# A change to a kernel

A Trainium2 kernel in raw Bass. Each change is traced through the code before it is run; then its result is given, and at the end why.

## The inputs

From the reference program:

~~~python
kernel_name = 'mk_vit_tower_d1_tok_img1024_r4_9f3988'
~~~

The reference program's inputs, by name, type and shape:

~~~text
x: float32 [4, 512, 256, 4]
L0_tok_weight: float32 [256, 4]
L0_tok_weighted_sum: float32 [256, 256]
L0_attn_W_qkv: float32 [256, 768]
L0_attn_b_qkv: float32 [768]
L0_attn_W_proj: float32 [256, 256]
L0_attn_b_proj: float32 [256]
L0_ffn_Wr: float32 [256, 8]
L0_ffn_br: float32 [8]
L0_ffn_W1: float32 [8, 256, 1024]
L0_ffn_b1: float32 [8, 1024]
L0_ffn_W2: float32 [8, 1024, 256]
L0_ffn_b2: float32 [8, 256]
~~~

## The kernel

This version passes the check below. Parts that the changes do not touch are left out, as marked.

~~~python
import math
from contextlib import ExitStack
import concourse.bass as bass
from concourse import mybir
F32 = mybir.dt.float32
F32R = mybir.dt.float32r
BF16 = mybir.dt.bfloat16
U32 = mybir.dt.uint32
ALU = mybir.AluOpType
ACT = mybir.ActivationFunctionType
AX = mybir.AxisListType
P = 128
NB, T, C = 4, 512, 256
XD = 4
NT = T // P
CH = C // P
H, D = 16, 16
NG, GH = 4, 4
N = NB * T
E, CAP, HID = 8, 512, 1024
# ... lines 21 to 30 left out
NA = NG * NT * GH
NU = NG * 2 * GH
LEAD = 26
MIDDLE = 16
def slopes():
    start = 2.0 ** (-(2.0 ** -(math.log2(H) - 3)))
    return [start * start**i for i in range(H)]
class Signal:
    def __init__(self, semaphore, per, by=1):
        self.sem, self.per, self.by = semaphore, per, by
        self.credit = per * by
    def at(self, batch, event):
        assert -self.per <= event < self.per
        return batch * self.credit + (self.credit + self.by * (event + 1))
def embedding_steps(first, last):
    order = ["turn_x 0 new", "turn_ln 1 old", "turn_x 1 new", "embed 0 new", "qk 0 old", "turn_x 2 new",
             "embed 1 new", "norm 0 new", "qk 1 old", "store 0 old", "turn_x 3 new", "qk 2 old", "store 1 old",
             "embed 2 new", "norm 1 new", "qk 3 old", "store 2 old", "value 0 old", "norm 2 new", "embed 3 new",
             "store 3 old", "value 1 old", "turn_ln 0 new", "norm 3 new"]
    steps = []
    for step in order:
        what, n, batch = step.split()
        if not (first if batch == "old" else last):
            steps.append((what, int(n), int(batch == "new")))
        if last and what in ("qk", "value"):
            steps += [("max", len([s for s in steps if s[0] == "max"]) + i, 0) for i in range(3 if what == "qk" else 2)]
    return steps
def attention_steps(batch, start, end, first, last):
    steps = []
    after = {5: ("turn_y", 0), 6: ("turn_y", 1), 7: ("project", 0), 8: ("project", 1), 13: ("route", 0),
             15: ("rank", 0)}
    before = {8: ("stats", 0), 9: ("stats", 1), 10: ("norm", 0), 11: ("turn_rows", 0), 12: ("turn_rows", 1)}
    between = {10: ("norm", 1), 14: ("pick", 0)}
    ahead = {16: ("load", 0), 18: ("load", 1), 17: ("copy_v", 0), 20: ("copy_v", 1), 24: ("load", 2),
             28: ("copy_v", 2)}
    own = {1: ("load", 3), 5: ("copy_v", 3)}
    for u in range(start, end):
        if u in ahead and not last:
            steps.append((*ahead[u], batch + 1))
        if u in own and not first:
            steps.append((*own[u], batch))
        g, whose = (u // 8 - 1, batch) if u >= 8 else (u // 8 - 1 + NG, batch - 1)
        begun = u >= 8 or not first
        if u % 8 == 4 and begun:
            steps.append(("heads_out", g, whose))
        maxima = [("max", a, batch) if a < NA else ("max", a - NA, batch + 1)
                  for a in (LEAD + 2 * u, LEAD + 2 * u + 1) if a < NA or not last]
        if u in before and not first:
            steps.append((*before[u], batch - 1))
        steps += maxima[:1]
        if u in between and not first:
            steps.append((*between[u], batch - 1))
        steps += [("scores", u, batch)] + maxima[1:]
        if u % 8 == 3:
            if u // 8 + 1 < NG:
# ... lines 86 to 95 stand in the diff
            steps.append((*after[u], batch - 1))
        if u == 14 and not first:
            steps.append(("choose", 0, batch - 1))
    return steps
def attention_begin():
    steps = [("copy_v", 0, 0), ("rows", 0, 0)] + [("max", a, 0) for a in range(16, LEAD)]
    steps += [("copy_v", g, 0) for g in range(1, NG)]
    return steps + attention_steps(0, 0, MIDDLE, first=True, last=False)
def attention_round(batch):
    return (attention_steps(batch, MIDDLE, NU, first=False, last=False)
            + attention_steps(batch + 1, 0, MIDDLE, first=False, last=False))
# ... lines 107 to 113 stand in the diff
               ("choose", 0, last), ("rank", 0, last)])
def split_product(pe, out, left, right, start, stop):
    pe.matmul(out, left[0], right[0], start=start, stop=False)
    pe.matmul(out, left[0], right[1], start=False, stop=False)
    return pe.matmul(out, left[1], right[0], start=False, stop=stop)
def tower(nc, x, tok_weight, tok_sum, w_qkv, b_qkv, w_proj, b_proj, w_router, b_router, w1, b1, w2, b2,
          identity, earlier, relative, relative_block, stack_rows, q_scale, expert_numbers, token_numbers,
          empty_numbers, out):
    slope = slopes()
    x_tiles = x.rearrange("b (t p) i d -> (b t) p (i d)", p=P)
    out_tiles = out.rearrange("(n p) c -> n p c", p=P)
    with ExitStack() as whole:
        def sb(name, shape, dt, scope=whole):
            return scope.enter_context(nc.sbuf_tensor(name, shape, dt))
        def two(name, shape, dt, scope=whole):
            return [sb(f"{name}{i}", shape, dt, scope) for i in range(2)]
        def sem(name):
            return whole.enter_context(nc.semaphore(name))
        def signal(name, per, by=1):
            return Signal(sem(name), per, by)
        slots = nc.dram_tensor("slots", [E * CAP, ROW], F32, kind="Internal").ap()
        parts = nc.dram_tensor("parts", [NB, 2, 2, H * D, T], F32, kind="Internal").ap()
        bank = [whole.enter_context(nc.psum_tensor(f"bank{i}", [P, 512], F32)) for i in range(8)]
        idle = sem("idle")
        scattered = sem("scattered")
        ident = sb("ident", [P, P], F32)
        b1T = sb("b1T", [P, E * KH], F32)
        x_tiles_in = sb("x_tiles_in", [P, 2, C * XD], F32)
        h_and_ln = sb("h_and_ln", [P, 2, NT, C], F32)
        w1_raw = x_tiles_in.rearrange("p i n -> p (i n)").rearrange("p (c n) -> p c n", c=CH)
        w2_raw = h_and_ln.rearrange("p i t c -> p (i t) c")
        q_stack = sb("q_stack", [P, NG, GH, T], F32R)
        quarter = q_stack.rearrange("p g h t -> p g (h t)")
        w1_first = [quarter[:, i, :].rearrange("p (c n) -> p c n", c=CH) for i in range(2)]
        w2_first = [quarter[:, 2 + i, :].rearrange("p (k n) -> p k n", n=C) for i in range(2)]
        tokens = whole.enter_context(ExitStack())
        def tk(name, shape, dt):
            return sb(name, shape, dt, tokens)
        masked = [tk(f"masked{i}", [P, T], BF16) for i in range(3)]
        top_score = [tk(f"top_score{i}", [P, NT, GH], F32) for i in range(2)]
        empty = tk("empty", [P, NS, ROW], F32)
        wproj = tk("wproj", [P, CH, C], F32)
        wr = tk("wr", [P, CH, E], F32)
        br_all = tk("br_all", [P, E], F32)
        before = tk("before", [P, P], BF16)
        ones = tk("ones", [P, P], BF16)
        ident16 = tk("ident16", [P, P], BF16)
        rel = tk("rel", [P, 2 * T - P], F32)
        rel_block = tk("rel_block", [P, P], BF16)
        numbers = tk("numbers", [P, E], F32)
        token_id = tk("token_id", [P, NT], F32)
        power = tk("power", [P, 1], F32)
        run = tk("run", [P, E], BF16)
        k_stack = tk("k_stack", [P, NG, GH, T], F32R)
        residual = tk("residual", [P, NB * NT, C], F32)
# ... lines 169 to 171 left out
        stack_loaded = [signal(f"stack_loaded{g}", 1, 16 * 8) for g in range(NG)]
# ... lines 173 to 176 left out
        def load_stacks(sp, b, g):
            for which, stack, order in ((0, q_stack, Q_PARTS), (1, k_stack, K_PARTS)):
                for i, part in enumerate(order):
                    src = parts[b, which, part, g * GH * D:(g + 1) * GH * D, :]
                    sp.dma_start(stack[i * D:(i + 1) * D, g, :, :].bitcast(F32),
                                 src.rearrange("(h d) t -> d h t", d=D)).then_inc(stack_loaded[g].sem, 16)
        def max_products(pe, b, n, k, since):
            g, t, hd = n // 16, n % 16 // GH, n % GH
            if n % 16 == 0:
                pe.wait_ge(stack_loaded[g].sem, stack_loaded[g].at(b, 0))
            pe.wait_ge(s_done.sem, s_done.at(b, n - since))
            pe.matmul(psS[k % 3][:, :], q_stack[0:MROW, g, hd, t * P:(t + 1) * P],
                      k_stack[0:MROW, g, hd, :], start=True, stop=True).then_inc(s_full.sem, 1)
        def max_of_tile(dve, b, n, k):
            g, t, hd = n // 16, n % 16 // GH, n % GH
            dve.wait_ge(s_full.sem, s_full.at(b, n))
            dve.sem_inc(idle, 1)
            first = T - P - t * P
            dve.tensor_tensor_reduce(masked[k % 3][:, :], psS[k % 3][:, :], rel[:, first:first + T],
                                     1.0, LOWEST, ALU.add, ALU.max,
                                     top_score[g % 2][:, t, hd:hd + 1]).then_inc(s_done.sem, 1)
# ... lines 198 to 211 left out
        with ExitStack() as embedding:
# ... lines 213 to 218 left out
            rows32 = em("rows32", [8, 2, T], F32)
# ... lines 220 to 236 left out
            lnT = two("lnT", [P, CH, T], F32R, embedding)
            qk_raw = em("qk_raw", [P, 2, T], F32)
            wtok32 = qk_raw[:, 0, :].rearrange("p (c n) -> p c n", c=CH)
            qk_part = two("qk_part", [P, 2, T], F32R, embedding)
# ... lines 241 to 294 left out
            def rounds(engine, body, then=lambda: None):
                body(-1, embedding_steps(first=True, last=False))
                then()
                with engine.Fori(0, NB - 1) as b:
                    body(b, embedding_steps(first=False, last=False))
                body(NB - 1, embedding_steps(first=False, last=True))
            with nc.Block() as block:
                @block.sync
                def _(sp):
# ... lines 304 to 322 left out
                    for g in range(NG):
# ... lines 324 to 361 left out
                def _(pe):
# ... lines 363 to 371 left out
                    def body(b, steps):
                        for what, n, new in steps:
                            e = b + new
                            if what == "turn_x":
                                pe.wait_ge(x_loaded[n % 2].sem, x_loaded[n % 2].at(e, n // 2))
                                xv = x_tile[n % 2].rearrange("p (i d) -> p i d", d=XD)
                                for half in range(2):
                                    pe.wait_ge(xt_done.sem, xt_done.at(e, 2 * n + half - 2))
                                    for k in range(4 * half, 4 * half + 4):
                                        d, ih = k // CH, k % CH
                                        last = pe.transpose(bank_x[half][:, (k % 4) * P:(k % 4 + 1) * P],
# ... lines 383 to 433 left out
                def _(act):
# ... lines 435 to 440 left out
                    def constant_rows():
                        act.wait_ge(later_loaded, 16 * len(later_loads))
                        for half, stack in ((0, q_stack), (1, k_stack)):
                            act.wait_ge(cleared[half], 1)
                            act.dma_start(stack[SPLIT:SPLIT + ALIBI, :, :, :].rearrange("p g h t -> p (g h) t")
                                          .bitcast(F32),
                                          rows32[0:ALIBI, half, :].unsqueeze(1).to_broadcast([ALIBI, H, T])
                                          ).then_inc(rows_placed, 16)
                            act.dma_start(stack[MROW:P, :, :, :].rearrange("p g h t -> p (g h) t").bitcast(F32),
                                          rows32[ALIBI:ALIBI + 2, half, :].unsqueeze(1).to_broadcast([2, H, T])
                                          ).then_inc(rows_placed, 16)
                    def body(b, steps):
                        for what, n, new in steps:
                            e = b + new
                            if what == "turn_x":
                                act.wait_ge(em_full.sem, em_full.at(e, n - 2))
                                for half in range(2):
                                    act.wait_ge(xt_full.sem, xt_full.at(e, 2 * n + half))
                                    act.activation(xT[n % 2][0][:, 4 * half:4 * half + 4, :],
                                                   bank_x[half][:, :].rearrange("p (k n) -> p k n", n=P),
# ... lines 461 to 488 left out
                def _(dve):
# ... lines 490 to 518 left out
                    def body(b, steps):
                        for what, n, new in steps:
                            e = b + new
                            if what == "turn_x":
                                for half in range(2):
                                    dve.wait_ge(xt_high.sem, xt_high.at(e, 2 * n + half))
                                    dve.tensor_tensor(xT[n % 2][1][:, 4 * half:4 * half + 4, :],
                                                      bank_x[half][:, :].rearrange("p (k n) -> p k n", n=P),
                                                      xT[n % 2][0][:, 4 * half:4 * half + 4, :],
# ... lines 528 to 541 left out
                                dve.wait_ge(rstd_ready.sem, rstd_ready.at(e, n))
                                dve.tensor_scalar(ln[:, n, :], h[:, n, :], moments[:, n, 0:1], rstd[:, n:n + 1],
                                                  ALU.subtract, ALU.mult).then_inc(ln_ready.sem, 1)
                            elif what == "turn_ln":
                                dve.wait_ge(lt_high.sem, lt_high.at(e, n))
                                dve.tensor_tensor(lnT[1][:, :, 2 * n * P:2 * (n + 1) * P],
                                                  bank_l.rearrange("p (c n) -> p c n", c=CH),
                                                  lnT[0][:, :, 2 * n * P:2 * (n + 1) * P],
                                                  ALU.subtract).then_inc(lt_done.sem, 1)
                            elif what == "max":
                                max_of_tile(dve, 0, n, n)
                            elif what == "value":
                                dve.wait_ge(v_full.sem, v_full.at(b, n))
                                dve.tensor_tensor(v_all[:, bass.ds(b * NT + 2 * n, 2), :],
                                                  bank_v.rearrange("p (t c) -> p t c", c=C),
                                                  bv_all[:, :].unsqueeze(1).to_broadcast([P, 2, C]),
                                                  ALU.add).then_inc(v_done.sem, 1)
                    rounds(dve, body, constants_and_qkv)
                    dve.wait_ge(turned, 2)
                    dve.tensor_copy(b1T[:, :], bank_v[:, 0:E * KH])
        v_aug = tk("v_aug", [P, NT, H, 2 * D], F32)
        m_raw = tk("m_raw", [GH, T], F32)
        m_rows = tk("m_rows", [GH, 2, T], F32R)
        probs = [tk(f"probs{i}", [P, GH, 2, T], F32) for i in range(2)]
        heads_t = tk("heads_t", [P, T], F32)
        denom = tk("denom", [P, NT, GH], F32)
        y = tk("y", [P, NT, C], F32)
        yT = tk("yT", [P, CH, T], F32)
        stats = tk("stats2", [P, NT, 6], F32)
        moments = tk("moments2", [P, NT, 2], F32)
        var_eps = tk("var_eps2", [P, NT], F32)
        rstd = tk("rstd2", [P, NT], F32)
        shift = tk("shift", [P, NT], F32)
        minus_shift = tk("minus_shift", [P, NT], F32)
        h = tk("h2", [P, NT, C], F32)
        rows = tk("rows", [P, NT, ROW], F32)
        rowsT = tk("rowsT", [P, CH, T], F32)
        logits = tk("logits", [P, NT, E], F32)
        top8 = tk("top8", [P, NT, 8], F32)
        top_at = tk("top_at", [P, NT, 8], U32)
        top_expert = tk("top_expert", [P, NT, 8], F32)
        hot = [tk(f"hot{i}", [P, NT, E], F32) for i in range(2)]
        sel = tk("sel", [P, NT, E], BF16)
        sel_sum = tk("sel_sum", [P, E], F32)
        gap = tk("gap", [P, NT], F32)
        gap_exp = tk("gap_exp", [P, NT], F32)
        gap_sum = tk("gap_sum", [P, NT], F32)
        picked = [tk(f"picked{i}", [P, NT, E], F32) for i in range(2)]
        rank = tk("rank", [P, 2, NT], F32)
        dropped = tk("dropped", [P, 2, NT], F32)
        slot = tk("slot", [P, 2, NT], F32)
        slot_at = tk("slot_at", [P, 2, NT], U32)
        v_cleared = sem("v_cleared")
        v_copied = signal("v_copied", NG)
        p_full, p_done = signal("p_full", 2 * NU), signal("p_done", 2 * NU)
        rows_turned = signal("rows_turned", NG)
# ... lines 598 to 604 stand in the diff
        y_ready = signal("y_ready", NG)
        y_turned, y_out = signal("y_turned", CH), signal("y_out", CH)
        projected = signal("projected", 2)
        h_ready = signal("h_ready", 2)
        h_stored = [signal(f"h_stored{i}", 1, 16) for i in range(2)]
        moments_ready = signal("moments_ready2", 2)
        var_ready, rstd_ready = signal("var_ready2", 2), signal("rstd_ready2", 2)
        shift_half, shift_ready = signal("shift_half", 2), signal("shift_ready", 2)
        row_ready = signal("row_ready", NT)
        stats_done = signal("stats_done2", NT)
        r_turned, r_out = signal("r_turned", CH), signal("r_out", CH)
        routed, logits_ready = signal("routed", 1), signal("logits_ready", 1)
        VEC = 11
        vec = signal("vec", VEC)
        sel_ready = signal("sel_ready", 1)
        gap_ready, gap_done = signal("gap_ready", 1), signal("gap_done", 1)
        ranked, ranks_out = signal("ranked", 1), signal("ranks_out", 1)
        slot_ready = signal("slot_ready", 1)
        psO, psP, psM = bank[3], bank[4:7], bank[7]
        def numbered(steps):
            counts = {}
            for what, n, b in steps:
                yield what, n, b, counts.get(what, 0)
                counts[what] = counts.get(what, 0) + 1
        def since(k):
            return 3 if k >= 3 else 1
        def rounds2(engine, body):
            body(attention_begin())
            with engine.Fori(0, NB - 1) as b:
                body(attention_round(b))
            body(attention_end())
        with nc.Block() as block:
            @block.sync
            def _(sp):
                for s in [m_loaded, *h_stored, w_loaded]:
                    sp.sem_inc(s.sem, s.credit)
                load_weights(sp, 0, 0)
                def body(steps):
                    for what, n, b, _ in numbered(steps):
                        if what == "load":
                            sp.wait_ge(p_full.sem, p_full.at(b, 16 * n + 15 - 2 * NU))
                            sp.sem_inc(idle, 1)
                            load_stacks(sp, b, n)
                        elif what == "rows":
                            sp.wait_ge(m_split.sem, m_split.at(b, n))
                            for hd in range(GH):
                                sp.dma_start(q_stack[MROW:MROW + 2, n, hd, :].bitcast(F32),
                                             m_rows[hd:hd + 1, :, :].bitcast(F32)).then_inc(m_loaded.sem, 16)
                        elif what == "project":
                            sp.wait_ge(h_ready.sem, h_ready.at(b, n))
                            sp.sem_inc(idle, 1)
                            sp.dma_start(out_tiles[bass.ds(b * NT + 2 * n, 2)].rearrange("n p c -> p n c"),
                                         h[:, 2 * n:2 * n + 2, :]).then_inc(h_stored[n].sem, 16)
                rounds2(sp, body)
                sp.wait_ge(w_split.sem, w_split.at(0, 0))
                load_weights(sp, 0, 1)
                for stored in h_stored:
                    sp.wait_ge(stored.sem, stored.at(NB - 1, 0))
            @block.tensor
            def _(pe):
                for s in (p_full, rows_turned, values_done, heads_turned, y_turned, projected, r_turned,
                          routed, ranked):
                    pe.sem_inc(s.sem, s.credit)
                last_use = [(ranks_out, 0, -1)]
                def psM_after(done, b, event):
                    signal_, batch_, event_ = last_use[0]
                    pe.wait_ge(signal_.sem, signal_.at(batch_, event_))
                    last_use[0] = (done, b, event)
                def body(steps):
                    for what, n, b, k in numbered(steps):
                        if what == "max":
                            max_products(pe, b, n, k, since(k))
                        elif what == "rows":
                            pe.wait_ge(s_done.sem, s_done.at(b, 16 * n + 15))
                            psM_after(rows_out, b, n)
                            for t in range(NT):
                                last = pe.transpose(psM[0:GH, t * P:(t + 1) * P], top_score[n % 2][:, t, :],
                                                    ident[:, :])
                            last.then_inc(rows_turned.sem, 1)
                        elif what == "scores":
                            g, half, hd = n // 8, n % 8 // GH, n % GH
                            if n % 8 == 0:
                                pe.wait_ge(m_loaded.sem, m_loaded.at(b, g))
                            for i in range(2):
                                s, out_bank = 2 * half + i, psP[(2 * k + i) % 3]
# ... lines 690 to 710 stand in the diff
                            psM_after(y_ready, b, n)
                            for t in range(NT):
                                last = pe.transpose(psM[:, t * P:(t + 1) * P], heads_t[:, t * P:(t + 1) * P],
                                                    ident[:, :])
                            last.then_inc(heads_turned.sem, 1)
                        elif what == "turn_y":
                            pe.wait_ge(y_ready.sem, y_ready.at(b, NG - 1))
                            psM_after(y_out, b, n)
                            for t in range(NT):
                                last = pe.transpose(psM[:, t * P:(t + 1) * P], y[:, t, n * P:(n + 1) * P],
                                                    ident[:, :])
                            last.then_inc(y_turned.sem, 1)
                        elif what == "project":
                            pe.wait_ge(y_out.sem, y_out.at(b, CH - 1))
                            psM_after(h_ready, b, n)
                            for t in (2 * n, 2 * n + 1):
                                for c in range(CH):
                                    last = pe.matmul(psM[:, (t % 2) * C:(t % 2 + 1) * C],
                                                     yT[:, c, t * P:(t + 1) * P], wproj[:, c, :],
                                                     start=(c == 0), stop=(c == CH - 1))
                            last.then_inc(projected.sem, 1)
                        elif what == "turn_rows":
                            psM_after(r_out, b, n)
                            for t in range(NT):
                                if n == 0:
                                    pe.wait_ge(row_ready.sem, row_ready.at(b, t))
                                last = pe.transpose(psM[:, t * P:(t + 1) * P], rows[:, t, n * P:(n + 1) * P],
                                                    ident[:, :])
                            last.then_inc(r_turned.sem, 1)
                        elif what == "route":
                            pe.wait_ge(r_out.sem, r_out.at(b, CH - 1))
                            psM_after(logits_ready, b, 0)
                            for t in range(NT):
                                for c in range(CH):
                                    last = pe.matmul(psM[:, t * E:(t + 1) * E], rowsT[:, c, t * P:(t + 1) * P],
                                                     wr[:, c, :], start=(c == 0), stop=(c == CH - 1))
                            last.then_inc(routed.sem, 1)
                        elif what == "rank":
                            pe.wait_ge(sel_ready.sem, sel_ready.at(b, 0))
                            psM_after(ranks_out, b, 0)
                            for t in range(NT):
                                o = psM[:, t * E:(t + 1) * E]
                                pe.matmul(o, before[:, :], sel[:, t, :], start=True, stop=False)
                                for t0 in range(t):
                                    pe.matmul(o, ones[:, :], sel[:, t0, :], start=False, stop=False)
                                last = pe.matmul(o, ones[:, :], run[:, :], start=False, stop=True)
                            last.then_inc(ranked.sem, 1)
                rounds2(pe, body)
            @block.scalar
            def _(act):
                for s in (p_done, rows_out, heads_out, y_out, row_ready, r_out, gap_done):
                    act.sem_inc(s.sem, s.credit)
                def body(steps):
                    for what, n, b, k in numbered(steps):
                        if what == "rows":
                            act.wait_ge(rows_turned.sem, rows_turned.at(b, n))
                            act.wait_ge(m_loaded.sem, m_loaded.at(b, n - 1))
                            act.activation(m_rows[:, 0, :], psM[0:GH, :], ACT.Copy)
                            act.activation(m_raw[:, :], psM[0:GH, :], ACT.Copy).then_inc(rows_out.sem, 1)
# ... lines 770 to 782 stand in the diff
                            act.wait_ge(y_turned.sem, y_turned.at(b, n))
                            act.activation(yT[:, n, :], psM[:, :], ACT.Copy).then_inc(y_out.sem, 1)
                        elif what == "norm":
                            if n == 0:
                                act.wait_ge(scattered, b * (2 * NT * 16) + 16)
                            act.wait_ge(shift_ready.sem, shift_ready.at(b, n))
                            for t in (2 * n, 2 * n + 1):
                                act.activation(rows[:, t, 0:C], h[:, t, :], ACT.Identity, bias=minus_shift[:, t:t + 1],
                                               scale=rstd[:, t:t + 1]).then_inc(row_ready.sem, 1)
                        elif what == "turn_rows":
                            act.wait_ge(r_turned.sem, r_turned.at(b, n))
                            act.activation(rowsT[:, n, :], psM[:, :], ACT.Copy).then_inc(r_out.sem, 1)
                        elif what == "rank":
                            act.wait_ge(gap_ready.sem, gap_ready.at(b, 0))
                            act.activation(gap_exp[:, :], gap[:, :], ACT.Exp).then_inc(gap_done.sem, 1)
                rounds2(act, body)
            @block.vector
            def _(dve):
                for s in (w_high, denom_ready, y_ready, h_ready, moments_ready, logits_ready, vec, sel_ready,
                          gap_ready, ranks_out, slot_ready, stats_done):
                    dve.sem_inc(s.sem, s.credit)
                dve.memset(v_aug[:, :, :, D:2 * D], 0.0).then_inc(v_cleared, 1)
                dve.wait_ge(v_cleared, 1)
                dve.memset(v_aug[:, :, :, D:D + 1], 1.0).then_inc(v_cleared, 1)
                def route(b, settle):
                    dve.wait_ge(routed.sem, routed.at(b, 0))
                    dve.tensor_tensor(logits[:, :, :], psM[:, 0:NT * E].rearrange("p (t e) -> p t e", e=E),
                                      br_all[:, :].unsqueeze(1).to_broadcast([P, NT, E]),
                                      ALU.add).then_inc(logits_ready.sem, 1)
                    dve.wait_ge(logits_ready.sem, logits_ready.at(b, 0))
                    dve.sem_inc(idle, 1)
                    for t in range(NT):
                        last = dve.max(top8[:, t, :], logits[:, t, :])
                    settle(last)
                def pick(settle):
                    dve.sem_inc(idle, 1)
                    for t in range(NT):
                        last = dve.max_index(top_at[:, t, :], top8[:, t, :], logits[:, t, :])
                    settle(last)
                    settle(dve.tensor_copy(top_expert[:, :, :], top_at[:, :, :]))
                def choose(b, settle):
                    for i in range(2):
                        last = dve.tensor_tensor(hot[i][:, :, :], numbers[:, :].unsqueeze(1).to_broadcast([P, NT, E]),
                                                 top_expert[:, :, i:i + 1].to_broadcast([P, NT, E]), ALU.is_equal)
                    settle(last)
                    dve.tensor_tensor(sel[:, :, :], hot[0][:, :, :], hot[1][:, :, :],
                                      ALU.add).then_inc(sel_ready.sem, 1)
                    dve.tensor_tensor(gap[:, :], top8[:, :, 1], top8[:, :, 0], ALU.subtract).then_inc(gap_ready.sem, 1)
                    dve.tensor_copy(rows[:, :, FIRST], top_expert[:, :, 0])
                    settle(dve.tensor_copy(rows[:, :, :].bitcast(U32)[:, :, TOKEN], token_id[:, :]))
                    dve.tensor_scalar(token_id[:, :], token_id[:, :], float(T), None, ALU.add)
                def place(b, settle):
                    dve.wait_ge(gap_done.sem, gap_done.at(b, 0))
                    settle(dve.tensor_scalar(gap_sum[:, :], gap_exp[:, :], 1.0, None, ALU.add))
                    settle(dve.reciprocal(rows[:, :, GATE1], gap_sum[:, :]))
                    dve.tensor_tensor(rows[:, :, GATE2], rows[:, :, GATE1], gap_exp[:, :], ALU.mult)
# ... lines 839 to 855 left out
                def body(steps):
                    own = [0]
                    for what, n, b, k in numbered(steps):
                        def settle(instruction):
                            instruction.then_inc(vec.sem, 1)
                            dve.wait_ge(vec.sem, vec.at(b, own[0]))
                            own[0] += 1
                        if what == "max":
                            if n % 16 == 0:
                                dve.wait_ge(rows_turned.sem, rows_turned.at(b, n // 16 - 2))
                                dve.sem_inc(idle, 1)
                            max_of_tile(dve, b, n, k)
                        elif what == "weights" and n == 0:
                            dve.wait_ge(p_full.sem, p_full.at(NB - 1, 2 * NU - 1))
                            high_weights(dve, 0, 0, w1_first, w2_first)
                        elif what == "heads":
                            dve.wait_ge(heads_turned.sem, heads_turned.at(b, n))
                            o = psM[:, :].rearrange("p (t h d) -> p t h d", t=NT, h=GH)
                            dve.reciprocal(denom[:, :, :], o[:, :, :, D]).then_inc(denom_ready.sem, 1)
                            dve.wait_ge(denom_ready.sem, denom_ready.at(b, n))
                            if n == 0:
                                dve.wait_ge(y_turned.sem, y_turned.at(b, -1))
                            dve.tensor_tensor(
                                y[:, :, n * GH * D:(n + 1) * GH * D].rearrange("p t (h d) -> p t h d", d=D),
                                o[:, :, :, 0:D], denom[:, :, :].unsqueeze(3).to_broadcast([P, NT, GH, D]),
                                ALU.mult).then_inc(y_ready.sem, 1)
                        elif what == "project":
                            dve.wait_ge(h_stored[n].sem, h_stored[n].at(b, -1))
                            dve.wait_ge(projected.sem, projected.at(b, n))
                            dve.tensor_tensor(h[:, 2 * n:2 * n + 2, :], psM[:, :].rearrange("p (t c) -> p t c", c=C),
                                              residual[:, bass.ds(b * NT + 2 * n, 2), :],
                                              ALU.add).then_inc(h_ready.sem, 1)
                        elif what == "stats":
                            dve.wait_ge(h_ready.sem, h_ready.at(b, n))
                            dve.sem_inc(idle, 1)
                            for t in (2 * n, 2 * n + 1):
                                dve.bn_stats(stats[:, t, :], h[:, t, :]).then_inc(stats_done.sem, 1)
                            for t in (2 * n, 2 * n + 1):
                                dve.wait_ge(stats_done.sem, stats_done.at(b, t))
                                dve.sem_inc(idle, 1)
                                last = dve.bn_aggr(moments[:, t, :], stats[:, t, :])
                            last.then_inc(moments_ready.sem, 1)
                        elif what == "route":
                            own[0] = 0
                            route(b, settle)
                        elif what == "pick":
                            pick(settle)
                        elif what == "choose":
                            choose(b, settle)
                        elif what == "rank":
                            place(b, settle)
                            assert own[0] == VEC - 1, own[0]
                rounds2(dve, body)
            @block.gpsimd
            def _(pool):
                for s in (w_split, v_copied, m_split, var_ready, rstd_ready, shift_half, shift_ready):
                    pool.sem_inc(s.sem, s.credit)
                pool.wait_ge(v_cleared, 2)
# ... lines 914 to 920 stand in the diff
                                v_all[:, bass.ds(b * NT, NT), n * GH * D:(n + 1) * GH * D]
                                .rearrange("p t (h d) -> p t h d", d=D)).then_inc(v_copied.sem, 1)
                        elif what == "rows":
                            pool.wait_ge(rows_out.sem, rows_out.at(b, n))
                            pool.wait_ge(m_loaded.sem, m_loaded.at(b, n - 1))
                            pool.tensor_tensor(m_rows[:, 1, :], m_raw[:, :], m_rows[:, 0, :],
                                               ALU.subtract).then_inc(m_split.sem, 1)
                        elif what == "weights":
                            if n == 0:
                                low_weights_1(pool, 0, 0, w1_first)
                            else:
                                low_weights_2(pool, w2_first)
                        elif what == "stats":
                            pool.wait_ge(moments_ready.sem, moments_ready.at(b, n))
                            pool.sem_inc(idle, 1)
                            pool.tensor_scalar(var_eps[:, 2 * n:2 * n + 2], moments[:, 2 * n:2 * n + 2, 1], EPS, None,
                                               ALU.add).then_inc(var_ready.sem, 1)
                            pool.wait_ge(var_ready.sem, var_ready.at(b, n))
                            pool.tensor_tensor(rstd[:, 2 * n:2 * n + 2], var_eps[:, 2 * n:2 * n + 2],
                                               power[:, :].to_broadcast([P, 2]), ALU.pow).then_inc(rstd_ready.sem, 1)
                            pool.wait_ge(rstd_ready.sem, rstd_ready.at(b, n))
                            pool.tensor_tensor(shift[:, 2 * n:2 * n + 2], moments[:, 2 * n:2 * n + 2, 0],
                                               rstd[:, 2 * n:2 * n + 2], ALU.mult).then_inc(shift_half.sem, 1)
                            pool.wait_ge(shift_half.sem, shift_half.at(b, n))
                            pool.sem_inc(idle, 1)
                            pool.tensor_scalar(minus_shift[:, 2 * n:2 * n + 2], shift[:, 2 * n:2 * n + 2], -1.0, None,
                                               ALU.mult).then_inc(shift_ready.sem, 1)
                        elif what == "rank":
                            pool.wait_ge(slot_ready.sem, slot_ready.at(b, 0))
                            pool.sem_inc(idle, 1)
                            for i in range(2):
                                for t in range(NT):
                                    pool.indirect_dma_start(
                                        out=slots[:, :],
                                        out_offset=bass.IndirectOffsetOnAxis(ap=slot_at[:, i, t:t + 1], axis=0),
                                        in_=rows[:, t, :], in_offset=None, bounds_check=E * CAP - 1,
                                        oob_is_err=False).then_inc(scattered, 16)
                rounds2(pool, body)
                pool.wait_ge(scattered, (1 + NB * 2 * NT) * 16)
        tokens.close()
        NP = E // 2
        w1_part = [w1_first, [t[:, :, :] for t in two("w1_part", [P, CH, HID], F32R)]]
        w2_part = [w2_first, [t[:, :, :] for t in two("w2_part", [P, KH, C], F32R)]]
        b2_all = two("b2_all", [P, C], F32)
        taken = two("taken", [P, NS, ROW], F32)
        takenT = [two(f"takenT{i}_", [P, CH, CAP], F32R) for i in range(2)]
        act_raw = two("act_raw", [P, CAP], F32)
        hidden = two("hidden", [P, KH, CAP], F32R)
        given = two("given", [P, NS, C], F32)
        number = sb("number", [P, 1], F32)
        gate_parts = two("gate_parts", [P, NS], F32)
        gate = two("gate", [P, NS], F32)
        number_ready = sem("number_ready")
        b2_loaded = [signal(f"b2_loaded{i}", 1, 16) for i in range(2)]
        taken_loaded = [signal(f"taken_loaded{i}", 1, 16) for i in range(2)]
# ... lines 976 to 1160 left out
def constants():
    import numpy as np
    f = np.float32
    p, t = np.arange(P)[:, None], np.arange(T)
# ... lines 1165 to 1168 left out
    column = np.arange(2 * T - P)[None, :] - (T - P)
    heads = 8 * np.arange(2)[None, :] + p // D
    return {
# ... lines 1172 to 1176 left out
        "q_scale": (D**-0.5 / np.array(slopes(), f)[heads]).astype(f),
# ... lines 1178 to 1181 left out
def kernel(**inputs):
# ... lines 1183 to 1187 left out
    for name, a in [*((k, inputs[k]) for k in _INS), *constants().items()]:
        a = _np.ascontiguousarray(a)
        arrays[f"in_{name}_dram"] = a
        args.append(nc.dram_tensor(f"in_{name}_dram", a.shape, mybir.dt.from_np(a.dtype), kind="ExternalInput").ap())
    args.append(nc.dram_tensor("out_0_dram", (N + CAP, C), F32, kind="ExternalOutput").ap())
    tower(nc, *args)
    r = _run(nc, [arrays], core_ids=[0])
    return _np.asarray(r.results[0]["out_0_dram"])[:N].reshape(NB, T, C)
~~~

## The check

Each version is built for the chip and then run in the instruction-level simulator with its race detector on. The run must end, and the outputs must be finite and agree with the reference within bounds. A version can fail by a data race, a semaphore race, a deadlock, NaN or inf, wrong values, a read of memory that it has not written, or a refusal by the build. The simulator fills memory that was never written with NaN and refuses most reads of bytes that still belong to an earlier tile.

## Change 1, to the kernel above

~~~diff
--- before.py
+++ after.py
@@ -86,10 +86,10 @@
                 steps.append(("rows", u // 8 + 1, batch))
             elif not last:
                 steps.append(("rows", 0, batch + 1))
-        if u >= 4:
-            steps.append(("values", u - 4, batch))
-        elif not first:
-            steps.append(("values", u - 4 + NU, batch - 1))
+        if u % 2 and u > 4:
+            steps.append(("values", (u - 5) // 2, batch))
+        elif u % 2 and not first:
+            steps.append(("values", (u - 5) // 2 + 4 * NG, batch - 1))
         if u % 8 == 4 and begun:
             steps.append(("heads", g, whose))
         if u in after and not first:
@@ -107,7 +107,7 @@
 def attention_end():
     last = NB - 1
     return (attention_steps(last, MIDDLE, NU, first=False, last=True) + [("weights", 0, 0)]
-            + [("values", n, last) for n in range(NU - 4, NU)] + [("heads_out", NG - 1, last), ("heads", NG - 1, last),
+            + [("values", 4 * NG - 2, last), ("values", 4 * NG - 1, last), ("heads_out", NG - 1, last), ("heads", NG - 1, last),
                ("turn_y", 0, last), ("turn_y", 1, last), ("project", 0, last), ("project", 1, last),
                ("stats", 0, last), ("stats", 1, last), ("weights", 1, 0), ("norm", 0, last), ("norm", 1, last),
                ("turn_rows", 0, last), ("turn_rows", 1, last), ("route", 0, last), ("pick", 0, last),
@@ -598,7 +598,7 @@
         rows_out = signal("rows_out", NG)
         m_split = signal("m_split", NG)
         m_loaded = signal("m_loaded", NG, 16 * GH)
-        values_done = signal("values_done", NU)
+        values_done = signal("values_done", 4 * NG)
         heads_out = signal("heads_out", NG)
         heads_turned = signal("heads_turned", NG)
         denom_ready = signal("denom_ready", NG)
@@ -690,21 +690,21 @@
                                 pe.wait_ge(p_done.sem, p_done.at(b, 2 * n + i - since(2 * k + i)))
                                 pe.matmul(out_bank[:, s * P:(s + 1) * P], ident16[:, :], rel_block[:, :],
                                           start=True, stop=True)
+                            for i in range(2):
+                                s, out_bank = 2 * half + i, psP[(2 * k + i) % 3]
                                 pe.matmul(out_bank[:, :], k_stack[:, g, hd, s * P:(s + 1) * P],
                                           q_stack[:, g, hd, :], start=False, stop=True,
                                           skip_group_check=True).then_inc(p_full.sem, 1)
                         elif what == "values":
-                            g, half, s, i = n // 8, n // 4, n // 2 % 4, n // 2 % 2
-                            columns = slice(n % 2 * (T // 2), (n % 2 + 1) * (T // 2))
+                            g, half, s, i = n // 4, n // 2, n % 4, n % 2
                             pe.wait_ge(p_done.sem, p_done.at(b, 8 * half + 7))
-                            if n % 8 == 0:
+                            if s == 0:
                                 pe.wait_ge(v_copied.sem, v_copied.at(b, g))
                                 pe.wait_ge(heads_out.sem, heads_out.at(b, g - 1))
                             for hd in range(GH):
-                                last = pe.matmul(psO[32 * hd:32 * hd + 32, columns], v_aug[:, s, g * GH + hd, :],
-                                                 probs[half % 2][:, hd, i, columns], start=(n % 8 == 0),
-                                                 stop=(n % 8 == 7), tile_position=(0, 32 * hd),
-                                                 skip_group_check=True)
+                                last = pe.matmul(psO[32 * hd:32 * hd + 32, :], v_aug[:, s, g * GH + hd, :],
+                                                 probs[half % 2][:, hd, i, :], start=(s == 0), stop=(s == NT - 1),
+                                                 tile_position=(0, 32 * hd))
                             last.then_inc(values_done.sem, 1)
                         elif what == "heads":
                             pe.wait_ge(heads_out.sem, heads_out.at(b, n))
@@ -770,13 +770,13 @@
                         elif what == "scores":
                             g, half, hd = n // 8, n % 8 // GH, n % GH
                             if hd == 0:
-                                act.wait_ge(values_done.sem, values_done.at(b, n - 5))
+                                act.wait_ge(values_done.sem, values_done.at(b, 2 * (n // GH) - 3))
                             for i in range(2):
                                 act.wait_ge(p_full.sem, p_full.at(b, 2 * n + i))
                                 act.activation(probs[n // GH % 2][:, hd, i, :], psP[(2 * k + i) % 3][:, :], ACT.Exp,
                                                scale=slope[g * GH + hd]).then_inc(p_done.sem, 1)
                         elif what == "heads_out":
-                            act.wait_ge(values_done.sem, values_done.at(b, 8 * n + 7))
+                            act.wait_ge(values_done.sem, values_done.at(b, 4 * n + 3))
                             act.wait_ge(heads_turned.sem, heads_turned.at(b, n - 1))
                             act.activation(heads_t[:, :], psO[:, :], ACT.Copy).then_inc(heads_out.sem, 1)
                         elif what == "turn_y":
@@ -914,7 +914,7 @@
                 def body(steps):
                     for what, n, b, _ in numbered(steps):
                         if what == "copy_v":
-                            pool.wait_ge(values_done.sem, values_done.at(b, 8 * n + 7 - NU))
+                            pool.wait_ge(values_done.sem, values_done.at(b, 4 * n + 3 - 4 * NG))
                             pool.sem_inc(idle, 1)
                             pool.tensor_copy(
                                 v_aug[:, :, n * GH:(n + 1) * GH, 0:D],
~~~

### Trace

1. The hunks, in order.
 - Hunk 1 (`attention_steps`): "values" steps go only on odd `u`, numbered `(u - 5) // 2`, and for the previous batch `(u - 5) // 2 + 4 * NG`.
 - Hunk 2 (`attention_end`): the tail becomes values 14 and 15.
 - Hunk 3: `values_done` gets `per` 4 * NG = 16 instead of NU = 32.
 - Hunk 4a ("scores" on `pe`): the loop over `i` becomes two loops, touching PSUM `psP` (banks 4 to 6), `p_done` and `p_full`.
 - Hunk 4b ("values" on `pe`): 512 columns per matmul into `psO` (bank 3), with new `start`/`stop`, and `skip_group_check` dropped.
 - Hunk 5 (`act`): new `values_done` events in "scores" and "heads_out".
 - Hunk 6 (`pool`): a new `values_done` event in "copy_v".

2. Hunks 1 and 2: is each of the 16 values steps emitted once? With NG = GH = 4, NU = 32. At u = 5, n = 0; at u = 19, n = 7; at u = 31, n = 13. In the next batch, u = 1 gives (-4)//2 + 16 = 14, and u = 3 gives 15, both charged to `batch - 1`. For the last batch the tail supplies 14 and 15. In the first batch u = 1 and u = 3 are skipped by `not first`. Every number 0 to 15 occurs once per batch, in order.

3. Hunk 3: are the event ranges legal? `at` asserts `-self.per <= event < self.per`, here -16 to 15. The scores wait asks for 2 * (n // GH) - 3, from -3 to 11. The heads_out wait asks for 3 to 15. The copy_v wait asks for -13 to -1. All fit, and `pe` credits `values_done` with 16 at the start. One increment follows per values step, so 16 per batch equals the credit.

4. Hunk 4b: do the indices match the old product? n = 0..3 gives g = 0, s = 0..3, i = 0, 1, 0, 1 and half = 0, 0, 1, 1. Score half h fills `probs[h % 2]` with tiles s = 2 * (h % 2) + i, so s and `probs[half % 2][:, hd, i, :]` agree. The wait `p_done.at(b, 8 * half + 7)` covers all eight exponentials of that half. For n = 2 * half the step sits at u = 4 * half + 5, after the last score of the half at u = 4 * half + 3.

5. Hunk 4b: do the accumulation flags hold? Each `hd` writes partitions 32 * hd to 32 * hd + 31, all 512 fp32 columns, which is one bank. The Trainium skill's PSUM page puts the clearing granularity at bank × 32-partition quadrant, so the four heads do not clear each other. s = 0 starts, s = 1 to 3 add, s = 3 stops. A 512-column moving operand is the stated maximum. Whether the group check accepts four groups open in four quadrants without `skip_group_check` is not shown; the hardware rule gives no objection.

6. Hunks 5 and 6: are the reuse waits right? Half h overwrites `probs[h % 2]`, last read by half h - 2, whose values are 2h - 4 and 2h - 3. The wait names 2h - 3. It is issued at u = 4h - 1, ahead of score u = 4h. For h = 0 this is event 13 of the previous batch, at u = 31; for h = 1 it is event 15, at u = 3 before u = 4. heads_out for g waits for 4g + 3, issued at u = 8g + 11, one step before u = 8g + 12. copy_v 1 at u = 20 needs value 7 of the earlier batch, issued at u = 19; copy_v 3 at u = 5 needs value 15, issued at u = 3. These close.

7. Hunk 4a, the steady state, k = 5 say. 2k + i is 10 and 11, so the banks are psP[1] and psP[2], two different banks. `since` is 3, so the waits are events 2n - 3 and 2n - 2, both from the preceding scores steps. Both bias matmuls then go out, followed by both main matmuls with `start=False`. Each bank's bias precedes its main product, so the sums and the reuse order hold. Nothing here waits on the step's own products.

8. Hunk 4a, the first trip. `numbered` restarts its counts in each body, so the first "scores" has k = 0. The printed rule is `return 3 if k >= 3 else 1`. For i = 0, `since(0)` is 1 and the wait is event 2n - 1, the preceding score's second exponential or the initial credit. For i = 1, `since(1)` is also 1, so the wait is `p_done.at(b, 2 * n + 1 - 1)`, event 2n. Which instruction gives event 2n?

9. Event 2n of `p_done` comes from the scalar engine's `act.activation(probs[...][:, hd, 0, :], psP[0], ACT.Exp, ...)`, after `act.wait_ge(p_full.sem, p_full.at(b, 2 * n))`. Event 2n of `p_full` comes from the main matmul of i = 0, `.then_inc(p_full.sem, 1)`. Before the change that matmul was issued inside trip i = 0, before the wait of trip i = 1. Now it stands in the second loop, after the wait of trip i = 1.

10. The numbers in `attention_begin`, b = 0, n = 0, k = 0. `p_full` and `p_done` have `per` 64, and each is credited 64 by its producer. For i = 0 the wait is 64 + (-1 + 1) = 64, which passes, and the bias goes to bank 4. For i = 1 the wait is 64 + 1 = 65. `p_done` stands at 64. The scalar engine waits for `p_full` ≥ 65, while `p_full` stands at 64. Could another printed line raise either semaphore? The printed increments are the two credits, the main matmul and the Exp, one each. A wait on the `pe` queue holds the matmuls written after it, so neither side can move.

11. Is the spot reached at all? The steps before it on `pe` are rows 0, maxima 16 to 25, then max 26 at u = 0. They wait for `s_done`, `rows_out` and, at scores 0, `m_loaded`; these are fed by the vector engine, scalar engine, GpSimd and DMAs, none of which needs a score product first. The copy_v waits for batch 0 are met by the initial credit. So `pe` arrives at scores 0 and stops there. k = 1 would be harmless: 2k = 2 waits for 2n - 1 and 2k + 1 = 3 uses since 3.

12. Weighing: the renumbering of values closes everywhere. The group check in step 5 is only an unknown. The cycle of step 10 is certain on every schedule, at the first score of the first batch: TensorE waits for an Exp whose input matmul it has not issued. The forecast is a deadlock.

Verdict before the run: it deadlocks (chance of passing: 3 in 100).

### Result

The version deadlocked.

~~~text
DeadlockException: Deadlock detected!
simulate(): machine quiescent with 45 timeline(s) still parked — deadlock:
  core 0 I-1504: parked on SemWait { wait: SyncWait { sync_type: semaphore, id: 153, ant_name: Some("m_split"), wait_mode: sem_ge_imm, wait_value: Some(6), wait_reg: None }, receive_overhead_ns: 0 }
  core 0 I-1750: parked on SemWait { wait: SyncWait { sync_type: semaphore, id: 150, ant_name: Some("p_done"), wait_mode: sem_ge_imm, wait_value: Some(65), wait_reg: None }, receive_overhead_ns: 29 }
~~~

## Trying a fix

Steps 8 to 10 found this fault: I-1750 is the TensorE wait for `p_done` at 65, which step 10 computed. I-1504, on `m_split` at 6, is `sp` at rows 1, held up downstream. The second trip must wait for event 2n - 1 instead.

~~~diff
--- before.py
+++ after.py
@@ -688,5 +688,5 @@
                             for i in range(2):
                                 s, out_bank = 2 * half + i, psP[(2 * k + i) % 3]
-                                pe.wait_ge(p_done.sem, p_done.at(b, 2 * n + i - since(2 * k + i)))
+                                pe.wait_ge(p_done.sem, p_done.at(b, 2 * n + i - max(since(2 * k + i), i + 1)))
                                 pe.matmul(out_bank[:, s * P:(s + 1) * P], ident16[:, :], rel_block[:, :],
                                           start=True, stop=True)
~~~

At k = 0 both trips wait for event 2n - 1, which covers every earlier Exp on all three banks, so the restart of the bank order stays safe. At k = 1 the distances remain 1 and 3, later 3 and 3. The event index never falls below -1. What remains is a fault the deadlock hid: the group check on the four open groups in `psO`. The disjoint quadrants make that the smaller risk. Chance of passing: 88 in 100.

The patched version passed the check.

The pass confirms that waiting for event 2n - 1 on the second trip of k = 0 ends the deadlock; the patched version was not run on a chip. The patch cures the fault and keeps every hunk: on that trip the second bias waits for the same event as the first, and no other wait changes. The try's "The event index never falls below -1" is false: in `attention_round` the next batch's scores 0 comes at k = 16, where the distance is 3 and the two waits name events -3 and -2. `at` accepts events down to -64 here, and the patch does not change these waits. The try also calls the group check a fault that the deadlock hid; this check shows no such fault, since the patched version keeps the "values" matmul of the change and passed. `max_products` issues one product per `s_done` wait, so it needs no such change.

## Why change 1 failed

The deciding rule comes from the code: a wait must not precede, on one in-order queue, the only instruction that can start the Exp it waits for. The old single loop kept each product ahead of the next trip's wait, so the short distance was harmless. A chip would hang likewise (not run); the Trainium skill's debugging page names unsatisfiable semaphore waits as a cause of hangs.

The trace in hindsight. The forecast was right, and by the real cause; steps 8 to 10 decided it and hold. Step 11 is false where it says "They wait for `s_done`, `rows_out`": at rows 0, `psM_after(rows_out, b, n)` waits for the previous `last_use`, `ranks_out.at(0, -1)` = 1, already credited; `rows_out` is only stored for the next use. The step also omits the `stack_loaded` wait at max 16. Its conclusion stands.

To carry over. When a loop that waits and then produces is split into all waits followed by all products, evaluate every wait's event at every trip, the first ones with special-cased distances such as `since` included, and check that none names an event that only a product now behind that wait can bring about.
